# A change to a kernel

A Trainium2 kernel in raw Bass. Each change is traced through the code before it is run; then its result is given, and at the end why.

## The inputs

From the reference program:

~~~python
kernel_name = 'mk_seq_postln_d1_jaxref_r8_03d467'
~~~

The reference program's inputs, by name, type and shape:

~~~text
L0_attn_x: float32 [1, 2048, 128]
L0_attn_W_in: float32 [784, 128]
L0_attn_dt_W: float32 [16, 16]
L0_attn_dt_b: float32 [16]
L0_attn_A_log: float32 [16]
L0_attn_D_param: float32 [16]
L0_attn_W_out: float32 [128, 128]
L0_attn_norm_w: float32 [128]
L0_ffn_keys: float32 [16, 128]
L0_ffn_w1: float32 [16, 512, 128]
L0_ffn_b1: float32 [16, 512]
L0_ffn_w2: float32 [16, 128, 512]
L0_ffn_b2: float32 [16, 128]
L0_ffn_rw: float32 [16, 128]
L0_ffn_rb: float32 [16]
~~~

## The kernel

This version passes the check below. Parts that the changes do not touch are left out, as marked.

~~~python
from contextlib import ExitStack
import numpy as np
import concourse.bass as bass
from concourse import mybir
ALU = mybir.AluOpType
ACT = mybir.ActivationFunctionType
AX_X = mybir.AxisListType.X
F32 = mybir.dt.float32
BF16 = mybir.dt.bfloat16
I32 = mybir.dt.int32
U32 = mybir.dt.uint32
P = 128
D = 128
S = 2048
NT = S // P
H, HD, NS = 16, 8, 16
Q = 64
NC = P // Q
# ... lines 19 to 23 left out
E, TOPK, F = 16, 4, 512
FB = F // P
NP = NT // 2
# ... lines 27 to 29 left out
EARLY = 5
NE = (EARLY * 2 * P * TOPK - E * (P - 1)) // P + 1
# ... lines 32 to 37 left out
ROW = D + 3 * TOPK
RA, RI, RG = D, D + TOPK, D + 2 * TOPK
# ... lines 40 to 43 left out
        self.base, self.unroll, self.off, self.peeled = base, unroll, off, peeled
# ... lines 45 to 86 left out
    for sem, v in waits:
        eng.wait_ge(sem, v)
def const_table():
# ... lines 90 to 94 left out
    cols["ebase"] = np.tile(np.arange(E) * S, (P, 1)) * 1.0
# ... lines 96 to 128 left out
def block_and_moe(nc, d, debug=None):
    at, _ = const_table()
    with ExitStack() as ctx:
        def sb(name, shape, dt=F32):
            return ctx.enter_context(nc.sbuf_tensor(name, shape, dt))
        def sem(name):
            return ctx.enter_context(nc.semaphore(name))
# ... lines 136 to 143 left out
        rows_all = sb("rows_all", [P, NT, ROW])
# ... lines 145 to 174 left out
        before = sb("before", [P, P], BF16)
        ones16 = sb("ones16", [P, P], BF16)
        def ring(n, name, shape, dt=F32):
            return [sb(f"{name}{i}", shape, dt) for i in range(n)]
        def two(name, shape, dt=F32):
            return ring(2, name, shape, dt)
# ... lines 181 to 184 left out
        cb = [view(4, P) for i in range(4)]
        sc = sc01 + [view(H, Q) for i in range(2)]
        bs = two("bs", [P, H * NS])
        xz = ring(4, "xz", [P, NC * D])
        yiT = two("yiT", [P, NC * D])
        st = two("st", [P, 2, D // 2])
# ... lines 191 to 206 stand in the diff
        own = sb("own", [P, 2, E])
        ae, aneg = sb("ae", [P, E]), sb("aneg", [P, E])
        cmp_, cnb, eeq, cnn = sb("cmp_", [P, E]), sb("cnb", [P, E]), sb("eeq", [P, E]), sb("cnn", [P, 2, E])
# ... lines 210 to 240 left out
        ve4, rv4, sh4 = (sb(n, [P, NT]) for n in ("ve4", "rv4", "sh4"))
        psum = {k: ctx.enter_context(nc.psum_tensor(f"bank{k}", [P, 512 * len(k)], F32)) for k in ("0", "1", "2", "34", "5", "67")}
        bank = [psum[k][:, i * 512:(i + 1) * 512] for k in ("0", "1", "2", "34", "5", "67") for i in range(len(k))]
        score_banks = (3, 4, 6, 7)
        late = bank[1]
        def turned_rows():
            return bank[7][:, 0:P]
        def hidden_bank(u):
# ... lines 249 to 255 stand in the diff
            return cst[:, at[name][0]:at[name][1]]
        def sm(name):
# ... lines 258 to 262 left out
        def chunk_totals(g, k):
            w = (NA, NB - NA, NT - NB)[g] * H
            return bank[7][:, k * w:(k + 1) * w] if g == 0 else bank[1][:, (2 + k) * w:(3 + k) * w]
        ld = {k: sem("ld_" + k) for k in "cst small dtlow xT0 xT1 xT2 xT3 win wout won k xp w1 w2 b2".split()}
        zero_set, zero_out = sem("zero_set"), sem("zero_out")
        z_mm, sil_act, wxd_done, xTp_pool = sem("z_mm"), sem("sil_act"), sem("wxd_done"), sem("xTp_pool")
        wc_mm, wc_cp, dtp_mm, dec_mm, dta_dve, exp_act, ln_act, expa_act = (
# ... lines 270 to 280 stand in the diff
        cnt_mm, c2, tb_mm, tab_done = (sem(n) for n in "cnt_mm c2 tb_mm tab_done".split())
        c1, tb0_mm, var_dve, rv_pool, ge_pool = (sem(n) for n in "c1 tb0_mm var_dve rv_pool ge_pool".split())
        names3 = "bt_mm h_mm yb_mm bt_act w1_dve w2_act ht_act yb_dve yw_act c_id id_dve gt_dve"
        s3 = {n: sem(n) for n in names3.split()}
# ... lines 285 to 287 left out
        sf = {n: sem(n) for n in names4.split()}
        y4in, oout = sems("y4in", NG), sem("oout")
# ... lines 290 to 294 left out
        def tile(stage, t, first=0):
            if first <= t < NT:
                stage(t)
        def pair(stage, m_, first=0):
            if first <= m_ < NP:
                stage(m_)
# ... lines 301 to 308 left out
        def _(sp):
# ... lines 310 to 319 left out
            sp.dma_start(xrows.rearrange("(e r) w -> r e w", e=E)[0:P, :, :],
                         zrow[:].unsqueeze(1).broadcast_to([P, E, ROW])).then_inc(zero_out, 16)
# ... lines 322 to 326 left out
            sp.wait_ge(s1["yi_mm"], NT - 2)
            for k in range(TOPK):
                sp.wait_ge(sent[k], 16 * 2 * EARLY)
# ... lines 330 to 361 left out
        def _(pe):
            mm = pe.matmul
            def after(done, n):
                if n > 0:
                    pe.wait_ge(done, n)
# ... lines 367 to 410 left out
            def key_squares(_):
                pe.wait_ge(ksq_done, 1)
# ... lines 413 to 416 left out
                mm(bank[5][:, 32:32 + E], wonat[:, :], winT[:, 768:784], start=True, stop=True).then_inc(ksq_mm, 1)
            def project(t):
# ... lines 419 to 421 left out
                pe.wait_ge(s1["cb_act"], t + 1)
# ... lines 423 to 437 left out
            def scores(t):
                after(s1["sm0_dve"], t)
                after(s1["sm1_dve"], t)
                pe.wait_ge(s1["cb_act"], t + 1)
# ... lines 442 to 451 left out
            def states(t):
# ... lines 453 to 457 left out
                for g in range(4):
                    j, r = divmod(g, 2)
# ... lines 460 to 478 stand in the diff
                after(s1["yit_act"], t)
                made["y_intra"] += 1
                for a in (0, 2, 1, 3):
                    if a < 2:
                        pe.wait_ge(s1[f"sm{a}_dve"], t + 1)
                    for c_ in range(4):
                        h = 4 * a + c_
# ... lines 486 to 499 stand in the diff
                    pe.wait_ge(wxd_done, 1)
                    pe.wait_ge(wo_done0, 2)
                after(s1["y_dve"], m_)
                for q in range(NC):
                    m = mm(bank[5][:, 256 + q * D:256 + (q + 1) * D], xTp[:, 2 * m_ + q, :], wxd[:, :], start=True, stop=True)
                m.then_inc(s1["xd_mm"], 1)
            def y_transpose(m_):
                if m_ == 0:
# ... lines 508 to 514 stand in the diff
            def out_product(m_):
# ... lines 516 to 524 stand in the diff
            def positions(m_):
# ... lines 526 to 538 stand in the diff
            pe.wait_ge(wc_cp, 1)
            pe.wait_ge(ld["small"], 16)
            pe.wait_ge(ones_dve, 1)
# ... lines 542 to 553 left out
            scores(0)
            decays(1)
            project(1)
# ... lines 557 to 559 left out
            states(1)
            def early_blocks():
# ... lines 562 to 594 stand in the diff
                    pe.wait_ge(s3["bt_act"], b.back(1).count())
                pe.transpose(turned_rows(), xb[b.slot(RB)][:, 0:D], ident).then_inc(s3["bt_mm"], 1)
# ... lines 597 to 612 left out
            def expert_out(b):
                u = b.slot(2)
                if b.mixed():
# ... lines 616 to 619 left out
                    for f in range(FB):
                        for h in range(2):
                            m = mm(out_bank(u)[h * HB:(h + 1) * HB, :], hT[u][:, f * P + h * HB:f * P + (h + 1) * HB],
                                   w2d[u][:, f, :] if h else w2s[:, bass.ds(ex, 1), f, :], start=(f == 0), stop=(f == FB - 1),
                                   skip_group_check=True)
# ... lines 625 to 630 left out
                for f in range(FB):
                    m = mm(out_bank(u), hT[u][:, f * P:(f + 1) * P], w2s[:, bass.ds(ex, 1), f, :],
# ... lines 633 to 637 left out
                        fn(s.back(lag))
            def moe(b):
# ... lines 640 to 655 stand in the diff
            pe.wait_ge(s1["s_act"], NT)
            pe.wait_ge(s1["sm0_dve"], NT)
            pe.wait_ge(s1["sm1_dve"], NT)
# ... lines 659 to 665 left out
            out_product(7)
            moe(2)
# ... lines 668 to 674 stand in the diff
            for b in range(16, NE):
                moe(b)
            pe.wait_ge(tab_done, 2)
            run_steps(pe, step3, NF - 1, 4, LO3, N3, first=NE)
# ... lines 679 to 693 left out
        def _(ve):
            tt, ts_, stt = ve.tensor_tensor, ve.tensor_scalar, ve.scalar_tensor_tensor
            def after(done, n):
                if n > 0:
                    ve.wait_ge(done, n)
            def by_head(a):
                return a.rearrange("p (h w) -> p h w", h=H)
            def skip_weights(_):
                ve.wait_ge(ld["win"], 16)
                tt(wxd[:].rearrange("p (h w) -> p h w", h=H), winT[:, 0:D].rearrange("p (h w) -> p h w", h=H),
                   sm("D_param").unsqueeze(2).broadcast_to([P, H, HD]), ALU.mult).then_inc(wxd_done, 1)
            def router_weights(_):
                ve.wait_ge(ld["k"], 16)
                tt(ksq[:], kT[:, 0, :], kT[:, 0, :], ALU.mult).then_inc(ksq_done, 1)
            def router_keys(_):
                ve.wait_ge(ld["k"], 16)
                stt(out=kw[:], in0=kT[:, 0, :], scalar=2.0, in1=kT[:, 1, :], op0=ALU.mult, op1=ALU.add).then_inc(kw_dve, 1)
                ve.wait_ge(ksq_mm, 1)
                stt(out=winT[:, 768:784], in0=bank[5][:, 16:16 + E], scalar=-1.0 / D, in1=kw[:], op0=ALU.mult,
                    op1=ALU.add).then_inc(kw_dve, 1)
            def take_xk(g):
                n = min(ZG, NT - g * ZG)
                ve.wait_ge(sil_act, g + 1)
                ve.tensor_copy(xk_all[:, g * ZG:g * ZG + n, :],
                               bank[Z_BANKS[g]][:, 0:n * DE].rearrange("p (k w) -> p k w", k=n)[:, :, D:DE]).then_inc(xk_dve, 1)
            def router_bias(_):
                ve.wait_ge(ksq_mm, 2)
                tt(kb[:], sm("rb"), bank[5][:, 16:16 + E], ALU.subtract).then_inc(kb_done, 1)
            def out_weights(_):
                ve.wait_ge(ld["wout"], 16)
                ts_(woutn[:, 0:D], woutT[:], sm("norm_w"), None, ALU.mult).then_inc(wo_done0, 1)
            def out_keys(_):
                ve.wait_ge(ksq_mm, 2)
# ... lines 727 to 729 left out
                ve.tensor_copy(before[:], c("before"))
                ve.tensor_copy(ones16[:], ones[:]).then_inc(bf_done, 1)
                ve.tensor_copy(rows_all[:, :, RI:RG], c("tokid").rearrange("p (t k) -> p t k", t=NT))
            def dt_inputs(g):
# ... lines 734 to 736 left out
                tt(dtu[:, lo:hi, :], bank[DT_BANKS[g]][:, lo * H:hi * H].rearrange("p (t h) -> p t h", t=n),
                   sm("dt_b").unsqueeze(1).broadcast_to([P, n, H]), ALU.add).then_inc(dtu_dve, 1)
# ... lines 739 to 741 left out
            def dt_steps(g):
# ... lines 743 to 749 left out
                stt(out=dA[:, lo:hi, :], in0=dts[:, lo:hi, :], scalar=-1.0,
                    in1=expA[:].unsqueeze(1).broadcast_to([P, n, H]), op0=ALU.mult, op1=ALU.mult).then_inc(dA_dve, 1)
            def chunk_sums(g):
# ... lines 753 to 763 left out
                tt(gs[:, k0:k1, :], ts[:, k0:k1, :], ts[:, k0 + 1:k1 + 1, :], ALU.add).then_inc(gs_dve, 1)
# ... lines 765 to 777 left out
            def take_x(t):
# ... lines 779 to 781 left out
                tt(xz[t % 4][:].rearrange("p (h q w) -> p q h w", h=H, q=NC),
                   by_head(bank[0][:, 0:D]).unsqueeze(1).broadcast_to([P, NC, H, HD]),
                   fBz[:, t, :, :].unsqueeze(3).broadcast_to([P, NC, H, HD]), ALU.mult).then_inc(s1["xz_dve"], 1)
            def carry_sum(t, q):
                if q == 0:
                    ve.wait_ge(s1["s_act"], t + 1)
                after(s1["h_dve"], t * NC + q)
                tt(st[q][:].rearrange("p j (a w) -> p j a w", a=2), hs[t % 4][:, q, :, :].rearrange("p j (a w) -> p j a w", a=2),
# ... lines 790 to 796 stand in the diff
                tt(to.rearrange("p j (h w) -> p (j h) w", h=HH), st[q][:].rearrange("p j (h w) -> p (j h) w", h=HH),
                   gm[:, k, :].unsqueeze(2).broadcast_to([P, H, HD]), ALU.mult).then_inc(s1["h_dve"], 1)
            def causal(t, r):
# ... lines 800 to 802 left out
                tt(sc[t % 4][:, r * HH:(r + 1) * HH, :].rearrange("p (b h) i -> p b h i", b=2),
                   two_banks.rearrange("p b (h i) -> p b h i", h=H // 4),
                   sm("causal").unsqueeze(1).unsqueeze(1).broadcast_to([P, 2, H // 4, Q]), ALU.mult).then_inc(s1[f"sm{r}_dve"], 1)
# ... lines 806 to 814 left out
                causal(t, 0)
            def causal1(t):
# ... lines 817 to 823 stand in the diff
                   fC[:, :, m_, :].unsqueeze(3).broadcast_to([P, NC, H, HD]), ALU.mult).then_inc(s1["ys_dve"], 1)
            def y_add(m_):
# ... lines 826 to 828 left out
                tt(y, y, bank[5][:, 256:256 + NC * D], ALU.add).then_inc(s1["y_dve"], 1)
# ... lines 830 to 837 left out
            def residual(m_):
                if m_ == 0:
                    ve.wait_ge(ld["xp"], 16)
                ve.wait_ge(s1["wo_mm"], m_ + 1)
# ... lines 842 to 854 left out
            def root_of_var(m_):
                if m_ == NP - 1:
                    ve.wait_ge(rv_pool, 1)
                else:
                    ve.wait_ge(s1["rv_act"], m_ + 1)
            def normed(m_):
                root_of_var(m_)
                for q in range(NC):
                    m = ts_(rows_all[:, 2 * m_ + q, 0:D], res[m_ % 2][:, q, :], mv[m_ % 2][:, q, 0:1], rv[m_ % 2][:, q:q + 1],
                            ALU.subtract, ALU.mult)
# ... lines 865 to 874 stand in the diff
                    op1=ALU.mult).then_inc(s1["nm_dve"], 1)
            def key_dots(m_):
                ve.wait_ge(s1["wo_mm"], m_ + 1)
# ... lines 878 to 886 stand in the diff
                for q in range(NC):
                    m = stt(out=lg[m_ % 2][:, q, :], in0=lt[m_ % 2][:, q, :], scalar=rv[m_ % 2][:, q:q + 1],
                            in1=kbx[m_ % 2][:, q, :], op0=ALU.mult, op1=ALU.add)
                m.then_inc(s1["lg_dve"], 1)
            def best(m_):
# ... lines 892 to 894 left out
                m.then_inc(s1["mx_dve"], 1)
            def best_ids(m_):
                ve.wait_ge(s1["mx_dve"], m_ + 1)
                for q in range(NC):
                    m = ve.max_index(i8[m_ % 2][:, q, :], v8[m_ % 2][:, q, :], lg[m_ % 2][:, q, :])
                m.then_inc(s1["ix_dve"], 1)
            def below_best(m_):
                ve.wait_ge(s1["mx_dve"], m_ + 1)
                after(s1["ge_act"], m_ - 1)
                tt(gd[m_ % 2][:], v8[m_ % 2][:, :, 0:TOPK], v8[m_ % 2][:, :, 0:1].broadcast_to([P, NC, TOPK]),
                   ALU.subtract).then_inc(s1["gd_dve"], 1)
            def one_hot(m_):
                ve.wait_ge(s1["ix_dve"], m_ + 1)
                tt(oh[m_ % 2][:], c("eids").rearrange("p (k e) -> p k e", k=TOPK).unsqueeze(1).broadcast_to([P, NC, TOPK, E]),
                   i8[m_ % 2][:, :, 0:TOPK].unsqueeze(3).broadcast_to([P, NC, TOPK, E]), ALU.is_equal).then_inc(s1["oh_dve"], 1)
            def chosen(m_):
                ve.wait_ge(s1["oh_dve"], m_ + 1)
                after(s1["pos_mm"], m_ - 1)
                with nc.allow_low_precision("0/1 values"):
                    ve.tensor_reduce(msk[m_ % 2][:], oh[m_ % 2][:].rearrange("p q k e -> p q e k"), AX_X,
                                     ALU.add).then_inc(s1["msk_dve"], 1)
# ... lines 916 to 950 stand in the diff
            ve.memset(ones[:], 1.0).then_inc(set_dve, 1)
            ve.memset(zrow[:], 0.0).then_inc(zero_set, 1)
            ve.memset(fBz[:], 0.0).then_inc(set_dve, 1)
            ve.wait_ge(set_dve, 2)
            for k in range(2):
                m = ve.memset(chunk[k * Q:(k + 1) * Q, k, :], 1.0)
            m.then_inc(ones_dve, 1)
            ve.wait_ge(wc_mm, 1)
# ... lines 959 to 965 stand in the diff
            ve.wait_ge(ld["small"], 16)
            skip_weights(0)
# ... lines 968 to 995 left out
            chunk_factors(2)
            chunk_factors(1)
# ... lines 998 to 1005 stand in the diff
            def early_float():
                ve.wait_ge(c1, 2)
                ve.tensor_copy(nbf[:, 0, :], nbi[:, 0, :]).then_inc(c1, 1)
            def early_scan():
                ve.wait_ge(c1, 3)
                ve.tensor_tensor_scan(cum[:], ones[:, 0:E], nbf[:, 0, :], 0.0, ALU.mult, ALU.add).then_inc(c1, 1)
            def early_cut():
                ve.wait_ge(c1, 4)
                ts_(fulls[:, 1:E + 1], cum[:], float(NE), None, ALU.min).then_inc(c1, 1)
            def early_place():
                ve.wait_ge(c1, 5)
                ts_(cmp_[:], fulls[:, 1:E + 1], c("part"), None, ALU.is_le).then_inc(c1, 1)
                tt(ae[:], fulls[:, 1:E + 1], fulls[:, 0:E], ALU.subtract).then_inc(c1, 1)
            def early_expert():
                ve.wait_ge(c1, 6)
                ve.tensor_reduce(ev[:], cmp_[:], AX_X, ALU.add).then_inc(c1, 1)
                tt(cnb[:], cmp_[:], fulls[:, 1:E + 1], ALU.mult).then_inc(c1, 1)
            def early_start():
                ve.wait_ge(c1, 9)
                ve.tensor_reduce(ib[:], cnb[:], AX_X, ALU.max).then_inc(c1, 1)
                ts_(aneg[:], ae[:], -float(P), float(HB - 1), ALU.mult, ALU.add)
            def early_rows():
                ve.wait_ge(c1, 10)
                stt(out=t2[:], in0=ib[:], scalar=-float(P), in1=c("part_rows"), op0=ALU.mult, op1=ALU.add).then_inc(c1, 1)
            def early_row():
                ve.wait_ge(c1, 11)
                stt(out=lo_[:], in0=ev[:], scalar=float(S), in1=t2[:], op0=ALU.mult, op1=ALU.add).then_inc(c1, 1)
# ... lines 1033 to 1038 stand in the diff
                ve.tensor_copy(tb[:, 0, 0:NE], early_tab[:, 0:NE])
                ve.tensor_copy(tbi[:, :, 0:NE], early_tab.rearrange("p (k b) -> p k b", k=2)).then_inc(tab_done, 1)
            def last_var():
                ve.wait_ge(s1["mv_dve"], NP)
                ve.wait_ge(s1["rv_act"], NP - 1)
                ts_(lnv[(NP - 1) % 2][:], mv[(NP - 1) % 2][:, :, 1], sm("eps")[:, 1:2], None, ALU.add).then_inc(var_dve, 1)
            for s in range(1, NP):
                if s > 1:
                    sum0(2 * s - 1)
# ... lines 1048 to 1054 stand in the diff
                pair(place, s - 3)
                tile(take_x, 2 * s, first=2)
                pair(slots, s - 3)
                pair(residual, s - 2)
                pair(key_dots, s - 2)
                if s == EARLY + 2:
                    early_units()
                pair(res_stats, s - 2)
# ... lines 1063 to 1100 left out
                pair(y_scale, s - 1)
                pair(y_add, s - 1)
            links = [0]
            def mark(ins):
                links[0] += 1
                ins.then_inc(c2, 1)
            def linked():
                ve.wait_ge(c2, links[0])
# ... lines 1109 to 1118 stand in the diff
                mark(ts_(nbi[:, 1, :], cnti[:], 6, None, ALU.arith_shift_right))
            def floats():
                linked()
                mark(ve.tensor_copy(nbf[:], nbi[:]))
            def scans():
                linked()
                ve.tensor_tensor_scan(cumu[:], ones[:, 0:E], nbf[:, 1, :], 0.0, ALU.mult, ALU.add)
                mark(ve.tensor_tensor_scan(cum[:], ones[:, 0:E], nbf[:, 0, :], 0.0, ALU.mult, ALU.add))
# ... lines 1127 to 1197 left out
            def ids(b):
# ... lines 1199 to 1211 left out
                ve.tensor_reduce(idg[r][:], sel8[u][:], AX_X, ALU.add).then_inc(s3["gt_dve"], 1)
            def row_ids(b):
# ... lines 1214 to 1218 left out
                tt(idi[r][:], idg[r][:, 0:1], skip, ALU.add).then_inc(s3["id_dve"], 1)
# ... lines 1220 to 1232 left out
            def out_bias(b):
# ... lines 1234 to 1243 left out
                tt(yb[u][:], out_bank(u), w1c[b.slot(RB)][:, F + FB:WB], ALU.add).then_inc(s3["yb_dve"], 1)
# ... lines 1245 to 1247 left out
                        fn(s.back(lag))
            def moe(b):
# ... lines 1250 to 1256 stand in the diff
            place(5)
            early_table()
# ... lines 1259 to 1262 left out
            ve.wait_ge(s1["yi_mm"], NT - 2)
# ... lines 1264 to 1283 left out
            place(6)
            slots(6)
# ... lines 1286 to 1292 stand in the diff
            key_dots(7)
            res_stats(7)
# ... lines 1295 to 1306 left out
            moe(7)
            one_hot(7)
# ... lines 1309 to 1315 stand in the diff
            slots(7)
            gates(7)
# ... lines 1318 to 1349 left out
            def sums(g):
                ve.wait_ge(y4in[g], 16)
                tt(s4[g], y4[g][:, :, 0:D], y4[g][:, :, D:2 * D], ALU.add).then_inc(sf["c_fin"], 1)
# ... lines 1353 to 1372 left out
        def _(ac):
            act, cp = ac.activation, ACT.Copy
            def after(done, n):
                if n > 0:
                    ac.wait_ge(done, n)
            def softplus_parts(g):
                lo, hi = DT_GROUPS[g]
                ac.wait_ge(dta_dve, g + 1)
                act(dta[:, lo:hi, :], dta[:, lo:hi, :], ACT.Exp).then_inc(exp_act, 1)
                ac.wait_ge(exp_act, g + 1)
                act(dta[:, lo:hi, :], dta[:, lo:hi, :], ACT.Ln, bias=ones[:, 0:1]).then_inc(ln_act, 1)
            def input_decay(g):
# ... lines 1385 to 1387 left out
                act(fE[:, lo:hi, :].rearrange("p t h -> p (t h)"), decay_sums(g)[:, 0:w], ACT.Exp, scale=-1.0).then_inc(fE_act, 1)
            def output_decay(g):
                lo, hi = GROUPS[g]
                w = (hi - lo) * H
                act(fC[:, :, lo // 2:hi // 2, :], decay_sums(g)[:, w:2 * w].rearrange("p (q m h) -> p q m h", q=NC, h=H),
                    ACT.Exp).then_inc(fC_act, 1)
            def chunk_decay(g):
# ... lines 1395 to 1397 left out
                act(gs[:, k0:k1, :], gs[:, k0:k1, :], ACT.Exp, scale=0.5).then_inc(gx_act, 1)
            def silu(g):
                ac.wait_ge(z_mm, g + 1)
                n = min(ZG, NT - g * ZG)
                act(sil_all[:, g * ZG:g * ZG + n, :], bank[Z_BANKS[g]][:, 0:n * DE].rearrange("p (k w) -> p k w", k=n)[:, :, 0:D],
                    ACT.Silu).then_inc(sil_act, 1)
            def take_states(t):
                ac.wait_ge(s1["st_mm"], t + 1)
                after(s1["sum_dve"], (t - 1) * NC)
# ... lines 1407 to 1413 stand in the diff
            def block_diag(t):
                ac.wait_ge(s1["cbt_mm"], t + 1)
                after(s1["sc_mm"], t - 1)
                for h in range(HR):
                    m = act(cbd[t % 2][:, :, :, h * Q:(h + 1) * Q],
                            bank[2][:, 0:2 * P].rearrange("p (j q i) -> p j q i", j=2, q=NC), cp, scale=sm("head2")[:, h:h + 1])
                m.then_inc(s1["bd_act"], 1)
            def take_b(t):
                ac.wait_ge(s1["xz_dve"], t + 1)
                after(s1["st_mm"], t - 1)
# ... lines 1424 to 1430 stand in the diff
                after(s1["lns_act"], m_ - 1)
                after(s1["sq_act"], m_)
                for q in range(NC):
                    m = act(ysq[:, q, :], yr[m_ % 2][:, q, :], ACT.Square, accum_out=ss[m_ % 2][:, q:q + 1])
                m.then_inc(s1["sq_act"], 1)
            def log_ms(m_):
                ac.wait_ge(s1["sq_act"], m_ + 1)
                after(s1["rs_act"], m_ - 1)
                act(lns[m_ % 2][:], ss[m_ % 2][:], ACT.Ln, scale=1.0 / D, bias=sm("eps")[:, 0:1]).then_inc(s1["lns_act"], 1)
            def inv_rms(m_):
                ac.wait_ge(s1["lns_act"], m_ + 1)
                after(s1["yg_dve"], m_ - 1)
                act(rs[m_ % 2][:], lns[m_ % 2][:], ACT.Exp, scale=-0.5).then_inc(s1["rs_act"], 1)
            def yT_copy(m_):
                ac.wait_ge(s1["yt_mm"], m_ + 1)
                after(s1["wo_mm"], m_ - 1)
                act(yT[m_ % 2][:].rearrange("p q d -> p (q d)"), late[:, 0:NC * D], cp).then_inc(s1["yt_act"], 1)
            def log_var(m_):
                ac.wait_ge(s1["mv_dve"], m_ + 1)
                after(s1["rv_act"], m_ - 1)
                act(lnv[m_ % 2][:], mv[m_ % 2][:, :, 1], ACT.Ln, bias=sm("eps")[:, 1:2]).then_inc(s1["lnv_act"], 1)
            def inv_dev(m_):
# ... lines 1453 to 1459 stand in the diff
                    m = act(rows_all[:, 2 * m_ + q, 0:D], res[m_ % 2][:, q, :], ACT.Identity, scale=rv[m_ % 2][:, q:q + 1],
                            bias=nmr[m_ % 2][:, q:q + 1])
                m.then_inc(s1["x2_act"], 1)
            def ids_packed(m_):
                ac.wait_ge(s1["ix_dve"], m_ + 1)
                act(rows_all[:, 2 * m_:2 * m_ + 2, RA:RI], i8[m_ % 2][:, :, 0:TOPK], cp).then_inc(s1["pk_act"], 1)
# ... lines 1466 to 1473 stand in the diff
            ac.preload_act_table_set("natural_log_exp_and_others")
            ac.wait_ge(ld["small"], 16)
            act(expA[:], sm("A_log"), ACT.Exp).then_inc(expa_act, 1)
            ac.wait_ge(set_dve, 3)
# ... lines 1478 to 1698 left out
~~~

## The check

Each version is built for the chip and then run in the instruction-level simulator with its race detector on. The run must end, and the outputs must be finite and agree with the reference within bounds. A version can fail by a data race, a semaphore race, a deadlock, NaN or inf, wrong values, a read of memory that it has not written, or a refusal by the build. The simulator fills memory that was never written with NaN and refuses most reads of bytes that still belong to an earlier tile. The race detector takes semaphore waits and drains, with what follows from them, as order. Queue order serves between TensorE's matmuls and transposes, except in the row-tile case below; on another engine it does not order a compute instruction's write after an earlier compute instruction's read, whatever the distance. It also counts as data races, when nothing orders them, two engines on one PSUM bank and 32-partition quadrant, reads included; two matmuls from different row tiles of one tiling mode into one bank and quadrant; and two Pool instructions in which different Q7 cores both read or both write the same 16 partitions, the cores being counted from each operand's start partition. A wait on an engine's compute instruction covers its earlier compute instructions. Most reads of SBUF or PSUM bytes last written under another tensor's name are refused, padding included.

## Change 1, to the kernel above

~~~diff
--- before.py
+++ after.py
@@ -191,16 +191,16 @@
         hs = ring(4, "hs", [P, NC, 2, D // 2])
         yr, yg, yT, res = (two(n, [P, NC, D]) for n in ("yr", "yg", "yT", "res"))
         ysq = sb("ysq", [P, NC, D])
-        ss, lns, rs, lnv, rv, xq, nmr = (two(n, [P, NC]) for n in ("ss", "lns", "rs", "lnv", "rv", "xq", "nmr"))
+        ss, lns, rs, lnv, rv, rw, xq, nmr = (two(n, [P, NC]) for n in ("ss", "lns", "rs", "lnv", "rv", "rw", "xq", "nmr"))
         bn, mv = two("bn", [P, NC, 6]), two("mv", [P, NC, 2])
         lg, lt, kbx = two("lg", [P, NC, E]), two("lt", [P, NC, E]), two("kbx", [P, NC, E])
         v8, i8 = two("v8", [P, NC, 8]), two("i8", [P, NC, 8], U32)
         gd, ge = two("gd", [P, NC, TOPK]), two("ge", [P, NC, TOPK])
-        gsum, gr = two("gsum", [P, NC]), two("gr", [P, NC])
+        gsum = two("gsum", [P, NC])
         oh, ohs = two("oh", [P, NC, TOPK, E]), two("ohs", [P, NC, TOPK, E])
-        msk, acc, acc1 = two("msk", [P, NC, E], BF16), two("acc", [P, E], BF16), sb("acch", [P, E], BF16)
+        msk, base = two("msk", [P, NC, E], BF16), [sb(f"base{i}", [P, E]) for i in range(2)]
         pos = two("pos", [P, NC, E])
-        slf, sli = two("slf", [P, NC, TOPK]), sb("sli", [P, NT, TOPK], I32)
+        sli = sb("sli", [P, NT, TOPK], I32)
         nbf, cum = sb("nbf", [P, 2, E]), sb("cum", [P, E])
         cnti, nbi = sb("cnti", [P, E], I32), sb("nbi", [P, 2, E], I32)
         fulls, cumu, cumx = sb("fulls", [P, E + 1]), sb("cumu", [P, E]), sb("cumx", [P, E])
@@ -249,7 +249,7 @@
             return bank[3 + u]
         def out_bank(u):
             return (bank[2], bank[0])[u][:, 0:D]
-        early_cnt, early_tab = late[:, 320:320 + E], bank[2][:, 0:2 * NE]
+        early_tab = bank[2][:, 0:2 * NE]
         xrows = nc.dram_tensor("xrows", (E * S, ROW), F32, kind="Internal").ap()
         yrows = nc.dram_tensor("yrows", (S * TOPK, D), F32, kind="Internal").ap()
         def c(name):
@@ -270,11 +270,11 @@
             sem(n) for n in "wc_mm wc_cp dtp_mm dec_mm dta_dve exp_act ln_act expa_act".split())
         dtu_dve, dts_dve, dA_dve, ts_dve, gs_dve, fE_act, fC_act, gx_act, fB_dve, gm_dve = (
             sem(n) for n in "dtu_dve dts_dve dA_dve ts_dve gs_dve fE_act fC_act gx_act fB_dve gm_dve".split())
-        ksq_done, ksq_mm, kb_done, wo_done0, set_dve, ones_dve, bf_done, kw_dve, xk_dve = (
-            sem(n) for n in "ksq_done ksq_mm kb_done wo_done0 set_dve ones_dve bf_done kw_dve xk_dve".split())
+        ksq_done, ksq_mm, kb_done, wo_done0, set_dve, ones_dve, bf_done, kw_dve, xk_dve, gsum_dve, rw_dve = (
+            sem(n) for n in "ksq_done ksq_mm kb_done wo_done0 set_dve ones_dve bf_done kw_dve xk_dve gsum_dve rw_dve".split())
         names = ("cbt_mm pj_mm st_mm sc_mm yc_mm yi_mm y_mm xd_mm yt_mm wo_mm pos_mm "
                  "xz_dve sum_dve h_dve sm0_dve sm1_dve ys_dve y_dve yg_dve res_dve mv_dve x2_dve xq_dve kl_dve nm_dve lg_dve "
-                 "mx_dve ix_dve gd_dve oh_dve msk_dve pk_dve acc1_dve acc_dve pl_dve ohs_dve sli_dve gsum_dve gate_dve "
+                 "mx_dve ix_dve gd_dve oh_dve msk_dve pk_dve pl_dve base_dve ohs_dve sli_dve gate_dve "
                  "cb_act bd_act b_act yit_act sq_act lns_act rs_act yt_act lnv_act rv_act x2_act pk_act s_act ge_act")
         s1 = {n: sem(n) for n in names.split()}
         sent, sent2 = sems("sent", TOPK), sems("sent_late", TOPK)
@@ -460,19 +460,19 @@
                     m = mm(bank[7][r * Q:(r + 1) * Q, 256 + j * Q:256 + (j + 1) * Q], bs[t % 2][:, g * Q:(g + 1) * Q],
                            xz[t % 4][:, g * Q:(g + 1) * Q], start=True, stop=True, skip_group_check=True)
                 m.then_inc(s1["st_mm"], 1)
-            def y_cross(t):
-                m_, s = t // 2, t % 2
-                if t == 0:
-                    pe.wait_ge(kb_done, 1)
+            def y_cross(m_):
+                if m_ == 0:
                     pe.wait_ge(fE_act, 1)
                     pe.wait_ge(fC_act, 1)
-                pe.wait_ge(s1["h_dve"], t * NC + 1)
-                pe.wait_ge(s1["cb_act"], t + 1)
+                pe.wait_ge(s1["h_dve"], (2 * m_ + 1) * NC + 1)
+                pe.wait_ge(s1["cb_act"], 2 * m_ + 2)
                 after(s1["y_dve"], m_)
                 for j in range(2):
                     for q in range(NC):
-                        m = mm(bank[5][s * Q:(s + 1) * Q, q * D + j * 64:q * D + (j + 1) * 64], cb[t % 4][:, j, q * Q:(q + 1) * Q],
-                               hs[t % 4][:, q, j, :], start=(j == 0 and q == 0), stop=False, skip_group_check=True)
+                        for s in range(2):
+                            m = mm(bank[5][s * Q:(s + 1) * Q, q * D + j * 64:q * D + (j + 1) * 64],
+                                   cb[(2 * m_ + s) % 4][:, j, q * Q:(q + 1) * Q], hs[(2 * m_ + s) % 4][:, q, j, :],
+                                   start=(j == 0 and q == 0), stop=False, skip_group_check=True)
                 m.then_inc(s1["yc_mm"], 1)
             def y_intra(t):
                 pe.wait_ge(s1["b_act"], made["project"])
@@ -486,14 +486,14 @@
                         m = mm(bank[0][32 * c_:32 * c_ + NC * HD, a * Q:(a + 1) * Q], xz[t % 4][:, h * NC * HD:(h + 1) * NC * HD],
                                sc[t % 4][:, a % 2 * 8 + a // 2 * 2 + c_ // 2 * 4 + c_ % 2, :], start=True, stop=True, skip_group_check=True)
                 m.then_inc(s1["yi_mm"], 1)
-            def y_back(t):
-                s = t % 2
-                y = bank[5][s * Q:(s + 1) * Q, 0:NC * D].rearrange("p (q a c w) -> p q a c w", q=NC, a=4, c=4)
+            def y_back(m_):
                 pick = ident.rearrange("p (c z q w) -> p q c z w", c=4, z=2, q=NC)[:, :, :, 0, :]
-                pe.wait_ge(s1["yit_act"], t + 1)
+                pe.wait_ge(s1["yit_act"], 2 * m_ + 2)
                 for a in range(4):
-                    m = mm(y[:, :, a, :, :], yiT[t % 2][:, a * Q:(a + 1) * Q], pick, start=False, stop=(a == 3),
-                           skip_group_check=True)
+                    for s in range(2):
+                        y = bank[5][s * Q:(s + 1) * Q, 0:NC * D].rearrange("p (q a c w) -> p q a c w", q=NC, a=4, c=4)
+                        m = mm(y[:, :, a, :, :], yiT[s][:, a * Q:(a + 1) * Q], pick, start=False, stop=(a == 3),
+                               skip_group_check=True)
                 m.then_inc(s1["y_mm"], 1)
             def skip_products(m_):
                 if m_ == 0:
@@ -508,7 +508,7 @@
                     pe.wait_ge(fC_act, 3)
                     pe.wait_ge(ts_dve, 3)
                 pe.wait_ge(s1["yg_dve"], m_ + 1)
-                after(s1["pl_dve"], m_)
+                after(s1["base_dve"], m_)
                 for q in range(NC):
                     m = pe.transpose(late[:, q * D:(q + 1) * D], yg[m_ % 2][:, q, :], ident)
                 m.then_inc(s1["yt_mm"], 1)
@@ -516,9 +516,6 @@
                 if m_ == 0:
                     pe.wait_ge(wo_done0, 2)
                 pe.wait_ge(s1["yt_act"], m_ + 1)
-                if m_ == EARLY:
-                    pe.wait_ge(s1["acc_dve"], EARLY)
-                    mm(early_cnt, ones16[:, :], acc[EARLY % 2][:, :], start=True, stop=True)
                 for q in range(NC):
                     m = mm(late[:, q * DE:(q + 1) * DE], yT[m_ % 2][:, q, :], woutn[:, :], start=True, stop=True)
                 m.then_inc(s1["wo_mm"], 1)
@@ -526,13 +523,11 @@
                 if m_ == 0:
                     pe.wait_ge(bf_done, 1)
                 pe.wait_ge(s1["msk_dve"], m_ + 1)
-                after(s1["acc_dve"], m_)
                 for q in range(NC):
-                    at_q = late[:, 288 + q * E:288 + (q + 1) * E]
-                    mm(at_q, before[:, :], msk[m_ % 2][:, q, :], start=True, stop=False)
-                    if q == 1:
-                        mm(at_q, ones16[:, :], msk[m_ % 2][:, 0, :], start=False, stop=False)
-                    m = mm(at_q, ones16[:, :], acc[m_ % 2][:, :], start=False, stop=True)
+                    mm(late[:, 288 + q * E:288 + (q + 1) * E], before[:, :], msk[m_ % 2][:, q, :], start=True, stop=(q == 0))
+                mm(late[:, 288 + E:288 + 2 * E], ones16[:, :], msk[m_ % 2][:, 0, :], start=False, stop=True)
+                for q in range(NC):
+                    m = mm(late[:, 320:320 + E], ones16[:, :], msk[m_ % 2][:, q, :], start=(q == 0), stop=(q == 1))
                 m.then_inc(s1["pos_mm"], 1)
             pe.wait_ge(ld["dtlow"], 16)
             mm(bank[5][:, 0:H], dtlow[:, 0:D], dtlow[:, D:D + H], start=True, stop=True).then_inc(wc_mm, 1)
@@ -562,33 +557,27 @@
                 pe.wait_ge(c1, 13)
                 mm(early_tab.rearrange("p (k b) -> p k b", k=2), ones[:, :], dg[:, 0:2, 0:NE], start=True, stop=True
                    ).then_inc(tb0_mm, 1)
-            def counts():
-                pe.wait_ge(s1["acc_dve"], NP)
-                pe.wait_ge(s1["y_dve"], NP)
-                mm(bank[5][:, 0:E], ones16[:, :], acc[NP % 2][:, :], start=True, stop=True).then_inc(cnt_mm, 1)
             def blocks():
                 pe.wait_ge(c2, LINKS_DG)
                 mm(bank[5][:, 64:64 + 4 * NBP], ones[:, :], dg[:].rearrange("p k b -> p (k b)"),
                    start=True, stop=True).then_inc(tb_mm, 1)
             for s in range(1, NP):
                 tile(project_cb, 2 * s, first=4)
-                tile(scores, 2 * s - 1)
+                tile(project, 2 * s, first=2)
                 pair(skip_products, s - 1)
-                tile(y_cross, 2 * s - 2)
-                tile(y_cross, 2 * s - 1)
                 pair(positions, s - 3)
                 pair(y_transpose, s - 2)
-                tile(project, 2 * s, first=2)
+                tile(states, 2 * s, first=2)
+                tile(scores, 2 * s - 1)
+                pair(y_cross, s - 1)
                 pair(out_product, s - 2)
                 tile(y_intra, 2 * s - 2)
-                tile(states, 2 * s, first=2)
                 tile(project_cb, 2 * s + 1, first=3)
+                tile(project, 2 * s + 1, first=3)
+                tile(states, 2 * s + 1, first=3)
                 tile(scores, 2 * s, first=2)
-                tile(project, 2 * s + 1, first=3)
-                tile(y_back, 2 * s - 2)
                 tile(y_intra, 2 * s - 1)
-                tile(states, 2 * s + 1, first=3)
-                tile(y_back, 2 * s - 1)
+                pair(y_back, s - 1)
             def rows_transpose(b):
                 pe.wait_ge(got[b.slot(RB)], b.rows_got(RB))
                 if b.had(1):
@@ -640,16 +629,14 @@
                 step3(Step(0, 4, b, True))
             scores(15)
             skip_products(7)
-            y_cross(14)
-            y_cross(15)
+            y_cross(7)
             positions(5)
             y_intra(14)
             y_transpose(6)
             early_blocks()
             out_product(6)
             y_intra(15)
-            y_back(14)
-            y_back(15)
+            y_back(7)
             pe.wait_ge(tab_done, 1)
             pe.wait_ge(ld["w1"], 16)
             pe.wait_ge(ld["w2"], 16)
@@ -668,7 +655,6 @@
             for b in range(3, 10):
                 moe(b)
             positions(7)
-            counts()
             for b in range(10, 16):
                 moe(b)
             blocks()
@@ -790,7 +776,7 @@
                    sS[t % 2][:, q, :, :].unsqueeze(2).broadcast_to([P, 2, 2, D // 4]), ALU.add).then_inc(s1["sum_dve"], 1)
             def carry_scale(t, q):
                 k = t * NC + q
-                after(s1["yc_mm"], t - 3 + q)
+                after(s1["yc_mm"], (t - 2 + q) // 2)
                 ve.wait_ge(gm_dve, 1 + (k >= NA * NC - 1) + (k >= NB * NC - 1))
                 ve.wait_ge(s1["sum_dve"], k + 1)
                 to = hs[t % 4][:, 1, :, :] if q == 0 else hs[(t + 1) % 4][:, 0, :, :]
@@ -817,7 +803,7 @@
                 causal(t, 1)
             def y_scale(m_):
                 ve.wait_ge(fC_act, 1 + (m_ >= NA // 2) + (m_ >= NB // 2))
-                ve.wait_ge(s1["y_mm"], 2 * m_ + 2)
+                ve.wait_ge(s1["y_mm"], m_ + 1)
                 after(s1["sq_act"], m_ - 1)
                 tt(yr[m_ % 2][:].rearrange("p q (h w) -> p q h w", h=H),
                    bank[5][:, 0:NC * D].rearrange("p (q h w) -> p q h w", q=NC, h=H),
@@ -865,10 +851,11 @@
                 m.then_inc(s1["x2_dve"], 1)
             def square_sums(m_):
                 root_of_var(m_)
-                stt(out=xq[m_ % 2][:], in0=mv[m_ % 2][:, :, 1], scalar=float(D), in1=rv[m_ % 2][:], op0=ALU.mult,
+                if m_ == NP - 1:
+                    tt(rw[m_ % 2][:], rv[m_ % 2][:], rv[m_ % 2][:], ALU.mult).then_inc(rw_dve, 1)
+                    ve.wait_ge(rw_dve, 1)
+                stt(out=xq[m_ % 2][:], in0=mv[m_ % 2][:, :, 1], scalar=-float(D), in1=rw[m_ % 2][:], op0=ALU.mult,
                     op1=ALU.mult).then_inc(s1["xq_dve"], 1)
-                ve.wait_ge(s1["xq_dve"], 2 * m_ + 1)
-                tt(xq[m_ % 2][:], xq[m_ % 2][:], rv[m_ % 2][:], ALU.mult).then_inc(s1["xq_dve"], 1)
             def neg_means(m_):
                 root_of_var(m_)
                 stt(out=nmr[m_ % 2][:], in0=mv[m_ % 2][:, :, 0], scalar=-1.0, in1=rv[m_ % 2][:], op0=ALU.mult,
@@ -878,9 +865,9 @@
                 tt(lt[m_ % 2][:], late[:, 0:NC * DE].rearrange("p (q w) -> p q w", q=NC)[:, :, D:DE],
                    xk_all[:, 2 * m_:2 * m_ + 2, :], ALU.add).then_inc(s1["kl_dve"], 1)
             def key_bias(m_):
-                ve.wait_ge(s1["xq_dve"], 2 * m_ + 2)
+                ve.wait_ge(s1["xq_dve"], m_ + 1)
                 tt(kbx[m_ % 2][:], kb[:].unsqueeze(1).broadcast_to([P, NC, E]),
-                   xq[m_ % 2][:].unsqueeze(2).broadcast_to([P, NC, E]), ALU.subtract).then_inc(s1["kl_dve"], 1)
+                   xq[m_ % 2][:].unsqueeze(2).broadcast_to([P, NC, E]), ALU.add).then_inc(s1["kl_dve"], 1)
             def logits(m_):
                 root_of_var(m_)
                 ve.wait_ge(s1["kl_dve"], 2 * m_ + 2)
@@ -916,35 +903,31 @@
             def pack_ids(m_):
                 ve.wait_ge(s1["ix_dve"], m_ + 1)
                 ve.tensor_copy(rows_all[:, 2 * m_:2 * m_ + 2, RA:RI], i8[m_ % 2][:, :, 0:TOPK]).then_inc(s1["pk_dve"], 1)
-            def count_chosen(m_):
-                ve.wait_ge(s1["msk_dve"], m_ + 1)
-                after(s1["pos_mm"], m_)
-                after(s1["acc_dve"], m_)
-                tt(acc1[:], acc[m_ % 2][:], msk[m_ % 2][:, 0, :], ALU.add).then_inc(s1["acc1_dve"], 1)
-                ve.wait_ge(s1["acc1_dve"], m_ + 1)
-                tt(acc[(m_ + 1) % 2][:], acc1[:], msk[m_ % 2][:, 1, :], ALU.add).then_inc(s1["acc_dve"], 1)
+            def next_base(m_):
+                now = c("ebase") if m_ == 0 else base[m_ % 2][:]
+                tt(base[(m_ + 1) % 2][:], late[:, 320:320 + E], now, ALU.add).then_inc(s1["base_dve"], 1)
             def place(m_):
                 ve.wait_ge(s1["pos_mm"], m_ + 1)
+                after(s1["base_dve"], m_)
+                now = c("ebase") if m_ == 0 else base[m_ % 2][:]
                 tt(pos[m_ % 2][:], late[:, 288:288 + NC * E].rearrange("p (q e) -> p q e", q=NC),
-                   c("ebase").unsqueeze(1).broadcast_to([P, NC, E]), ALU.add).then_inc(s1["pl_dve"], 1)
+                   now.unsqueeze(1).broadcast_to([P, NC, E]), ALU.add).then_inc(s1["pl_dve"], 1)
+                next_base(m_)
             def slots(m_):
                 ve.wait_ge(s1["pl_dve"], m_ + 1)
                 tt(ohs[m_ % 2][:], oh[m_ % 2][:], pos[m_ % 2][:].unsqueeze(2).broadcast_to([P, NC, TOPK, E]),
                    ALU.mult).then_inc(s1["ohs_dve"], 1)
-                ve.wait_ge(s1["ohs_dve"], 2 * m_ + 1)
-                ve.tensor_reduce(slf[m_ % 2][:], ohs[m_ % 2][:], AX_X, ALU.add).then_inc(s1["ohs_dve"], 1)
-                ve.wait_ge(s1["ohs_dve"], 2 * m_ + 2)
-                ve.tensor_copy(sli[:, 2 * m_:2 * m_ + 2, :], slf[m_ % 2][:]).then_inc(s1["sli_dve"], 1)
+                ve.wait_ge(s1["ohs_dve"], m_ + 1)
+                with nc.allow_low_precision("whole numbers below 2 ** 24"):
+                    ve.tensor_reduce(sli[:, 2 * m_:2 * m_ + 2, :], ohs[m_ % 2][:], AX_X, ALU.add).then_inc(s1["sli_dve"], 1)
             def gates(m_):
                 if m_ == NP - 1:
                     ve.wait_ge(ge_pool, 1)
+                    ve.tensor_reduce(gsum[m_ % 2][:], ge[m_ % 2][:], AX_X, ALU.add).then_inc(gsum_dve, 1)
+                    ve.wait_ge(gsum_dve, 1)
                 else:
                     ve.wait_ge(s1["ge_act"], m_ + 1)
-                ve.tensor_reduce(gsum[m_ % 2][:], ge[m_ % 2][:], AX_X, ALU.add).then_inc(s1["gsum_dve"], 1)
-                ve.wait_ge(s1["gsum_dve"], 2 * m_ + 1)
-                ve.reciprocal(gr[m_ % 2][:], gsum[m_ % 2][:]).then_inc(s1["gsum_dve"], 1)
-                ve.wait_ge(s1["gsum_dve"], 2 * m_ + 2)
-                tt(rows_all[:, 2 * m_:2 * m_ + 2, RG:ROW], ge[m_ % 2][:], gr[m_ % 2][:].unsqueeze(2).broadcast_to([P, NC, TOPK]),
+                tt(rows_all[:, 2 * m_:2 * m_ + 2, RG:ROW], ge[m_ % 2][:], gsum[m_ % 2][:].unsqueeze(2).broadcast_to([P, NC, TOPK]),
                    ALU.mult).then_inc(s1["gate_dve"], 1)
             for k in range(2):
                 ve.memset(chunk[:, k, :], 0.0).then_inc(set_dve, 1)
@@ -959,7 +942,6 @@
             ve.tensor_copy(wdt[:], bank[5][:, 0:H]).then_inc(wc_cp, 1)
             router_keys(0)
             ve.memset(hs[0][:, 0, :, :], 0.0)
-            ve.memset(acc[0][:], 0.0)
             ve.memset(fulls[:, 0:1], 0.0)
             ve.memset(pen[:, 0:NE], 0.0)
             ve.memset(gs[:, NT * NC - 1, :], 0.0).then_inc(set_dve, 1)
@@ -998,8 +980,8 @@
             sum1(1)
             scale1(1)
             def early_units():
-                ve.wait_ge(s1["wo_mm"], EARLY + 1)
-                ve.tensor_copy(cnti[:], early_cnt).then_inc(c1, 1)
+                ve.wait_ge(s1["base_dve"], EARLY)
+                tt(cnti[:], base[EARLY % 2][:], c("ebase"), ALU.subtract).then_inc(c1, 1)
             def early_shift():
                 ve.wait_ge(c1, 1)
                 ts_(nbi[:, 0, :], cnti[:], 7, None, ALU.arith_shift_right).then_inc(c1, 1)
@@ -1033,6 +1015,7 @@
             def early_diag():
                 ve.wait_ge(c1, 12)
                 ts_(dg[:, 0, 0:NE], ident[:, 0:NE], ev[:, 0:1], None, ALU.mult)
+                tt(aneg[:], aneg[:], c("ebase"), ALU.subtract)
                 ts_(dg[:, 1, 0:NE], ident[:, 0:NE], lo_[:, 0:1], None, ALU.mult).then_inc(c1, 1)
             def early_table():
                 ve.wait_ge(tb0_mm, 1)
@@ -1048,7 +1031,6 @@
                     scale0(2 * s - 1)
                     sum1(2 * s - 1)
                     scale1(2 * s - 1)
-                pair(count_chosen, s - 3)
                 tile(causal1, 2 * s - 1)
                 pair(gated, s - 2)
                 tile(causal0, 2 * s - 1)
@@ -1109,10 +1091,10 @@
             cnt = own[:, 0, :]
             cols = slice(NE, NBP)
             def units():
-                ve.wait_ge(cnt_mm, 1)
+                ve.wait_ge(s1["base_dve"], NP)
                 ve.wait_ge(c1, 13)
-                tt(cnti[:], bank[5][:, 0:E], aneg[:], ALU.add)
-                mark(ve.tensor_copy(cnt, bank[5][:, 0:E]))
+                tt(cnti[:], base[NP % 2][:], aneg[:], ALU.add)
+                mark(tt(cnt, base[NP % 2][:], c("ebase"), ALU.subtract))
             def shifts_of():
                 linked()
                 ts_(nbi[:, 0, :], cnti[:], 7, None, ALU.arith_shift_right)
@@ -1250,7 +1232,6 @@
                 step3(Step(0, 4, b, True))
             sum0(15)
             scale0(15)
-            count_chosen(5)
             causal1(15)
             gated(6)
             causal0(15)
@@ -1286,7 +1267,6 @@
             gated(7)
             ids(Step(0, 4, 0, True))
             moe(1)
-            count_chosen(6)
             moe(2)
             moe(3)
             residual(7)
@@ -1309,7 +1289,6 @@
             chosen(7)
             moe(8)
             moe(9)
-            count_chosen(7)
             pack_ids(7)
             moe(10)
             place(7)
@@ -1407,7 +1386,7 @@
                 act(sS[t % 2].rearrange("p q j (c w) -> p q (j c) w", w=HD),
                     bank[7][:, 256:384].rearrange("p (jc q w) -> p q jc w", q=NC, w=HD), cp).then_inc(s1["s_act"], 1)
             def cb_copy(t):
-                after(s1["yc_mm"], t - 3)
+                after(s1["yc_mm"], (t - 2) // 2)
                 after(s1["sc_mm"], t - 3)
                 ac.wait_ge(s1["cbt_mm"], t + 1)
                 act(cb[t % 4].rearrange("p k t -> p (k t)"), bank[2][:, :], cp).then_inc(s1["cb_act"], 1)
@@ -1424,7 +1403,7 @@
                 act(bs[t % 2][:], bank[0][:, 128:384], cp).then_inc(s1["b_act"], 1)
             def yiT_copy(t):
                 ac.wait_ge(s1["yi_mm"], t + 1)
-                after(s1["y_mm"], t - 1)
+                after(s1["y_mm"], t // 2)
                 act(yiT[t % 2][:], bank[0][:, 0:NC * D], cp).then_inc(s1["yit_act"], 1)
             def square(m_):
                 ac.wait_ge(s1["y_dve"], m_ + 1)
@@ -1453,7 +1432,8 @@
                 ac.wait_ge(s1["lnv_act"], m_ + 1)
                 after(s1["lg_dve"], m_ - 1)
                 after(s1["x2_act"], min(m_ - 1, NP - 2))
-                act(rv[m_ % 2][:], lnv[m_ % 2][:], ACT.Exp, scale=-0.5).then_inc(s1["rv_act"], 1)
+                act(rv[m_ % 2][:], lnv[m_ % 2][:], ACT.Exp, scale=-0.5)
+                act(rw[m_ % 2][:], lnv[m_ % 2][:], ACT.Exp, scale=-1.0).then_inc(s1["rv_act"], 1)
             def rows_normed(m_):
                 ac.wait_ge(s1["nm_dve"], m_ + 1)
                 for q in range(NC):
@@ -1466,8 +1446,9 @@
             def gate_exp(m_):
                 ac.wait_ge(s1["gd_dve"], m_ + 1)
                 after(s1["gate_dve"], m_ - 1)
-                act(ge[m_ % 2][:].rearrange("p q k -> p (q k)"), gd[m_ % 2][:].rearrange("p q k -> p (q k)"),
-                    ACT.Exp).then_inc(s1["ge_act"], 1)
+                for q in range(NC):
+                    m = act(ge[m_ % 2][:, q, :], gd[m_ % 2][:, q, :], ACT.Exp, accum_out=gsum[m_ % 2][:, q:q + 1])
+                m.then_inc(s1["ge_act"], 1)
             ac.dma_start(xT_all[:, 0:4 * P], d["xT"][:, 0:4 * P]).then_inc(ld["xT0"], 16)
             ac.dma_start(small[:], d["small"]).then_inc(ld["small"], 16)
             ac.dma_start(xT_all[:, 4 * P:8 * P], d["xT"][:, 4 * P:8 * P]).then_inc(ld["xT1"], 16)
~~~

### Trace

1. Hunks, in order.
   - Buffers: `rw` is added; `gr`, `acc`, `acc1` and `slf` go; `base` (two fp32 [P, E]) is new. `early_cnt` goes.
   - Semaphores: `gsum_dve`, `rw_dve` and `base_dve` are new; `acc_dve`, `acc1_dve` and the old s1 `gsum_dve` go.
   - PE: `y_cross` and `y_back` work per pair (bank 5). `y_transpose` waits on `base_dve`. `positions` puts counts into `late[:, 320:336]`. `counts()` goes. The main loop is reordered.
   - DVE: `carry_scale`, `y_scale`, `square_sums`, `key_bias`, `place` with `next_base`, `slots`, `gates`, `early_units`, `early_diag` and `units` change. `count_chosen` goes.
   - ACT: `cb_copy` and `yiT_copy` thresholds change, `inv_dev` also writes `rw`, and `gate_exp` accumulates into `gsum`.

2. `y_cross(m_)` waits `h_dve >= (2*m_+1)*NC+1 = 4m+3`. For tile t, `hs[t%4]` half 0 comes from increment 2t and half 1 from 2t+1. With t=2m+1 the larger is 4m+3, so all four halves are covered: m=0 needs 3, m=3 needs 15, m=7 needs 31. `cb_act` 2m+2 covers both `cb` tiles.
   Do the start flags damage sums in bank 5? Each s writes its own two quadrants (partitions 0-63 or 64-127), and the only `start=True` in them is j=0, q=0. The Trainium skill's PSUM page states that a first_mm clears written-bits over the bank and the written quadrants only. The later q and j outputs therefore overwrite clear columns. `skip_products` also uses start, but stands before `y_cross` and after the previous pair's `y_back`. This closes.

3. Reuse thresholds. `carry_scale(t,0)` overwrites tile t-4's half 1, whose reader is pair (t-4)//2, so count (t-2)//2 is needed and is what `(t - 2 + q) // 2` gives. For q=1 the reader is tile t-3, giving (t-1)//2, also met. `cb_copy` needs (t-2)//2 and has it. `yiT_copy(t)` needs pair (t-2)//2 done, count t//2, and has it. `y_scale` waits m_+1, one increment per `y_back`. All close.

4. The removed `kb_done` wait: can `y_cross(0)` overwrite `bank[5][:, 16:32]` before `router_bias` reads it? The position of `router_bias` among the DVE instructions is left out. `skip_products(0)` already waits for `wo_done0` 2 before touching bank 5, and it precedes `y_cross(0)`. Whether that wait covers the read depends on omitted lines, so no finding is taken.

5. The PE loop reorder, first trip, s=1. The new PE order is `project(2)`, `skip_products(0)`, `states(2)`, `scores(1)`, `y_cross(0)`, and so on.
   What does `states(2)` need? Its matmuls read `bs[t % 2]` and `xz[t % 4]`, here `bs[0]` and `xz[2]`. `bs[0]` for tile 2 is written by `take_b(2)`, which has `ac.wait_ge(s1["xz_dve"], t + 1)`, so `xz_dve >= 3`.
   The third `xz_dve` increment is `take_x(2)` on DVE. It is called by `tile(take_x, 2 * s, first=2)` at s=1.
   The wait lines of `states` are left out. In the passing prelude, however, `states(1)` runs before any `y_intra`, so no other printed `b_act` wait protects it. Its operand needs ordering of its own.

6. What stands before `take_x(2)` on DVE? The lines are contiguous: `tile(causal1, 2 * s - 1)`, `pair(gated, s - 2)`, `tile(causal0, 2 * s - 1)`, `pair(place, s - 3)`, `tile(take_x, 2 * s, first=2)`. At s=1 these are `causal1(1)`, `causal0(1)`, then `take_x(2)`.
   `causal(1, r)` multiplies score banks by the mask into `sc[1]` and increments `sm{r}_dve`. Its input is what `scores(1)` writes, and `scores(1)` itself waits for `sm0_dve` and `sm1_dve` at 1 before refilling those banks. The causal's exact wait line is left out, but it cannot read tile 1's scores until `scores(1)` has run.
   `causal1(1)` and `causal0(1)` therefore hold DVE until PE issues `scores(1)`.

7. Can another route break the ring? The chain is: PE `states(2)` ← ACT `take_b(2)` ← DVE `take_x(2)` ← DVE `causal1(1)` and `causal0(1)`, ahead of it on the queue ← PE `scores(1)`, which stands after `states(2)`.
   The sequence matters because an engine takes its own instructions in program order; on PE only weight loads are pulled ahead, not matmuls (the Trainium skill, TensorE page). `scores(1)` cannot pass the blocked `states(2)`.
   The prelude issues `scores(0)` only, and `tile(scores, 2 * s - 1)` is the only call for tile 1. `take_x(2)` cannot be earlier either, because `tile(take_x, 2 * s, first=2)` calls it at s=1, the loop's first trip.
   In the old order `scores(2*s-1)` came second in the trip and `states(2*s)` far later, so the ring did not exist. A middle trip, s=4, has the same form: `states(8)`, then `scores(7)`, against `causal1(7)`, then `take_x(8)`. The ring closes on the first trip on every schedule.

8. `positions` and `place`. The two `before` matmuls each start; the second clears bits, and the carry into the q=1 columns then adds to its set bits. The columns at 320 start and then add. `place(m_)` waits `base_dve` m, so `next_base(m_-1)` has completed before `next_base(m_)` overwrites `base[(m_+1)%2]`, and earlier reads are covered. For m_=0 `c("ebase")` is read instead of unwritten `base[0]`. `base` carries the ebase offset; `early_units` and `units` subtract it, and `aneg` has it subtracted in `early_diag`. This closes.

9. Router algebra. `rw = exp(-ln(var+eps))` equals rv squared, and the last pair forms it by `rv*rv` with a `rw_dve` wait. `xq` becomes negative and `key_bias` adds instead of subtracting. One `xq_dve` increment per pair matches `m_ + 1`. The `rv_act` increment sits on the later ACT instruction, which covers the write to `rv`. Sound.

10. `gates`. The old code multiplied `ge` by `gr`, the reciprocal of `gsum`. The new line multiplies by `gsum` while the retained next line still says `ALU.mult)`. For exponentials 1, 0.5, 0.3, 0.2, gsum is 2.0; the first gate becomes 2.0 where 0.5 was due. The stored gates are wrong by gsum squared. Whether the omitted final normalisation hides some of that cannot be settled here. `gate_exp` fills `gsum` before `ge_act`, so the order is sound and only the arithmetic is wrong.

11. Ranking. The wrong gate factor would show only when outputs are compared. The ring of steps 5 to 7 is met in the first trip of the loop, before any routed output exists, and does not depend on timing. The forecast is a hang, with PE at `states(2)`, ACT at `take_b(2)` and DVE at a causal mask of tile 1. Wrong gate values come second.

Verdict before the run: it deadlocks (chance of passing: 3 in 100).

### Result

The version deadlocked.

~~~text
DeadlockException: Deadlock detected!
simulate(): machine quiescent with 7 timeline(s) still parked — deadlock:
  Core 0: DVE waits for PE, PE waits for ACT, ACT waits for DVE.
  The program has branches, so an instruction said to be still to come may never run.
  Core 0: DVE is stuck at I-4704 (TensorTensor, kernel.py:789): sc_mm (Sem153) is 1 and must be >= 2. PE I-1161 (Matmult, kernel.py:449) would add 1, but comes 22 instructions after I-1136, where PE is stuck; 14 more instructions would add to it.
  Core 0: PE is stuck at I-1136 (EventSemaphore, just before kernel.py:460): b_act (Sem189) is 2 and must be >= 3. ACT I-7055 (Activation, kernel.py:1403) would add 1, but comes 1 instruction after I-7054, where ACT is stuck; 13 more instructions would add to it.
  Core 0: ACT is stuck at I-7054 (EventSemaphore, just before kernel.py:1403): xz_dve (Sem161) is 2 and must be >= 3. DVE I-4709 (TensorTensor, kernel.py:768) would add 1, but comes 3 instructions after I-4704, where DVE is stuck; 13 more instructions would add to it.
  Core 0: SP is stuck at I-69 (EventSemaphore, just before kernel.py:347): tab_done (Sem212) is 0 and must be >= 1. DVE I-5381 (TensorCopy, kernel.py:1023) would add 1, but comes 402 instructions after I-4704, where DVE is stuck; 1 more instruction would add to it.
  Core 0: PL is stuck at I-8326 (EventSemaphore, just before kernel.py:1604): x2_act (Sem197) is 0 and must be >= 1. ACT I-7122 (Activation, kernel.py:1440) would add 1, but comes 43 instructions after I-7054, where ACT is stuck; 5 more instructions would add to it.
~~~

## Trying a fix

Steps 5 to 7 found the ring: PE I-1136 waits for b_act 3, ACT I-7054 for xz_dve 3, DVE I-4704 for sc_mm 2. Both scores calls move ahead of the waits they can block, including y_transpose, since gated follows causal1. Step 10's gates also need a reciprocal.

~~~diff
--- before.py
+++ after.py
@@ -564,4 +564,5 @@
             for s in range(1, NP):
                 tile(project_cb, 2 * s, first=4)
+                tile(scores, 2 * s - 1)
                 tile(project, 2 * s, first=2)
                 pair(skip_products, s - 1)
@@ -569,12 +570,11 @@
                 pair(y_transpose, s - 2)
                 tile(states, 2 * s, first=2)
-                tile(scores, 2 * s - 1)
                 pair(y_cross, s - 1)
                 pair(out_product, s - 2)
                 tile(y_intra, 2 * s - 2)
                 tile(project_cb, 2 * s + 1, first=3)
+                tile(scores, 2 * s, first=2)
                 tile(project, 2 * s + 1, first=3)
                 tile(states, 2 * s + 1, first=3)
-                tile(scores, 2 * s, first=2)
                 tile(y_intra, 2 * s - 1)
                 pair(y_back, s - 1)
@@ -925,7 +925,9 @@
                     ve.wait_ge(ge_pool, 1)
                     ve.tensor_reduce(gsum[m_ % 2][:], ge[m_ % 2][:], AX_X, ALU.add).then_inc(gsum_dve, 1)
-                    ve.wait_ge(gsum_dve, 1)
+                    ve.wait_ge(gsum_dve, NP)
                 else:
                     ve.wait_ge(s1["ge_act"], m_ + 1)
+                ve.reciprocal(gsum[m_ % 2][:], gsum[m_ % 2][:]).then_inc(gsum_dve, 1)
+                ve.wait_ge(gsum_dve, m_ + 1 + (m_ == NP - 1))
                 tt(rows_all[:, 2 * m_:2 * m_ + 2, RG:ROW], ge[m_ % 2][:], gsum[m_ % 2][:].unsqueeze(2).broadcast_to([P, NC, TOPK]),
                    ALU.mult).then_inc(s1["gate_dve"], 1)
~~~

Each scores call again precedes the project and states of the next tile, and scores(2*s-1) precedes y_transpose, so the causal masks can finish. The gates divide by the sum once more; gsum_dve reaches 7 before the last pair, then 8 and 9. The risk lies in left-out ACT and DVE order: states still stands before out_product and y_intra, where another ring or a bank race could hide. Passing is more likely than not. Chance of passing: 72 in 100.

The patched version passed the check.

The pass confirms that the patched issue order ends and the outputs agree; the patched version was not run on a chip. The patch cures the ring. It gives up the lead that the change gave `project`, `skip_products`, `positions`, `y_transpose` and `states` over `scores`; `states(2 * s)` still stands ahead of `y_cross`, `out_product` and `y_intra`. The `reciprocal` hunk was never tested alone, so the need for it is not proven by a run.

## Why change 1 failed

The rule comes from the code and the message: a wait stalls its queue, so the increment it awaits must not depend on work behind it. Before the change, `scores(2 * s - 1)` was issued ahead of `y_transpose(s - 2)` and `states(2 * s)`, and `scores(2 * s)` ahead of `states(2 * s + 1)`.

A chip would hang too (not run): the semaphores are the program's own.

The trace in hindsight. Steps 5 to 7 decided the case, and they hold. Steps 5 and 6 rested on left-out lines, the wait in `states` and the wait in `causal`; the message supplies both. Step 7's claim for s=4 was not reached by the failing run.

The trace did not name a second likely ring: in the changed order `y_transpose(0)` at s=2 waits for `yg_dve`, likely raised by `gated(0)`, which DVE takes after `causal1(3)`, while `scores(3)` stood behind `y_transpose(0)`. The patched version removes that one as well.

Step 10's wrong gate factor was never run. The patched version does not have it, since it takes the reciprocal of `gsum` in place; whether left-out code would have hidden it stays open. Step 4's doubt about the removed `kb_done` wait: the patched version also lacks that wait and passed, which speaks for the simulator only.

To carry over. When a software-pipelined issue order is rearranged on one engine, follow each wait that a moved stage brings or now stands behind through the other engines' queues, on the first trip of each stage and on a steady trip, and check that no increment in the chain depends on work issued behind that wait on the same engine.
